# A change to a kernel

A Trainium2 kernel in Tile. Each change is traced through the code before it is run; then its result is given, and at the end why.

## The inputs

From the reference program:

~~~python
kernel_name = 'mk_perceiver_d1_seqx_r2_420c5b'
~~~

The reference program's inputs, by name, type and shape:

~~~text
x: float32 [8, 64, 512]
ctx_1024: float32 [8, 1601, 512]
L0_xattn_Wq: float32 [512, 512]
L0_xattn_Wk: float32 [512, 512]
L0_xattn_Wv: float32 [512, 512]
L0_xattn_gru_wih: float32 [1536, 512]
L0_xattn_gru_whh: float32 [1536, 512]
L0_xattn_gru_bih: float32 [1536]
L0_xattn_gru_bhh: float32 [1536]
L0_xattn_slot_norm_w: float32 [512]
L0_xattn_input_norm_w: float32 [512]
L0_attn_Wqkv: float32 [1536, 512]
L0_attn_bqkv: float32 [1536]
L0_attn_Wo: float32 [512, 512]
L0_attn_bo: float32 [512]
L0_ffn_router_w: float32 [512, 8]
L0_ffn_router_b: float32 [8]
L0_ffn_routed_w1: float32 [8, 512, 256]
L0_ffn_routed_w3: float32 [8, 512, 256]
L0_ffn_routed_w2: float32 [8, 256, 512]
L0_ffn_shared_w1: float32 [2, 512, 256]
L0_ffn_shared_w3: float32 [2, 512, 256]
L0_ffn_shared_w2: float32 [2, 256, 512]
~~~

## The kernel

This version passes the check below.

~~~python
from contextlib import ExitStack
import concourse.bass as bass
import concourse.tile as tile
from concourse import mybir
from concourse.bass import ts
from concourse.masks import make_identity
from concourse._compat import with_exitstack
F32 = mybir.dt.float32
I32 = mybir.dt.int32
AF = mybir.ActivationFunctionType
ALU = mybir.AluOpType
AX = mybir.AxisListType
P = 128
D = 512
DC = D // P
B, S = 8, 64
NPAIR = B * S // P
M = 1601
MT = 12
TAIL = M - MT * P
NMT = MT + 1
ITERS = 3
HEADS, HD = 16, 32
E, E_SH, HF = 8, 2, 256
RSQRT_SEED = 0x5F3759DF
@with_exitstack
def perceiver_kernel(
    ctx: ExitStack,
    tc: tile.TileContext,
    x, ctxp, wq, wk, wv, wihT, whhT, bih, bhh, snw, inw,
    wqkvT, bqkv, woT, bo,
    rw, rb, w1, w3, w2, sw1, sw3, sw2,
    out,
):
    nc = tc.nc
    const = ctx.enter_context(tc.tile_pool(name="const", bufs=1))
    big = ctx.enter_context(tc.tile_pool(name="big", bufs=19))
    tails = ctx.enter_context(tc.tile_pool(name="tails", bufs=2))
    small = ctx.enter_context(tc.tile_pool(name="small", bufs=3))
    ps = ctx.enter_context(tc.tile_pool(name="ps", bufs=8, space=bass.MemoryType.PSUM))
    phase = ctx.enter_context(ExitStack())
    def phase_pool(name):
        phase.close()
        return phase.enter_context(tc.tile_pool(name=name, bufs=1, reuse_waits="tile"))
    def chunk(name):
        return big.tile([P, 2048], F32, tag="chunk", name=name)
    def chunk3(name, a=DC):
        return chunk(name).rearrange("p (a f) -> p a f", a=a)
    def bank(name):
        return ps.tile([P, 512], F32, tag="bank", name=name)
    copies = [0]
    def evacuate(dst, src):
        copies[0] += 1
        if copies[0] % 2:
            nc.vector.tensor_copy(dst, src)
        else:
            nc.scalar.copy(dst, src)
    def rsqrt(dst, v, n, name):
        nc.vector.tensor_scalar(
            dst.bitcast(I32), v.bitcast(I32), 1, None, ALU.logical_shift_right
        )
        nc.vector.tensor_scalar(
            dst.bitcast(I32), dst.bitcast(I32), -1.0, float(RSQRT_SEED), ALU.mult, ALU.add
        )
        t = small.tile([P, 16], F32, tag="newton", name=f"newton_{name}")[:, :n]
        for _ in range(4):
            nc.vector.tensor_mul(t, dst, dst)
            nc.vector.scalar_tensor_tensor(t, t, -0.5, v, ALU.mult, ALU.mult)
            nc.vector.scalar_tensor_tensor(dst, t, 1.5, dst, ALU.add, ALU.mult)
    ident = const.tile([P, P], F32, name="ident")
    make_identity(nc, ident)
    ones = const.tile([P, 1], F32, name="ones")
    nc.gpsimd.memset(ones, 1.0)
    def transpose4(src, name, rows=P):
        pt = bank(f"tr_{name}").rearrange("p (c m) -> p c m", c=DC)
        for c in range(DC):
            nc.tensor.transpose(pt[:, c, :rows], src[:rows, ts(c, P)], ident[:rows, :rows])
        return pt[:, :, :rows]
    xall = const.tile([P, NPAIR, D], F32, name="xall")
    nc.sync.dma_start(xall, x.rearrange("(t p) d -> p t d", p=P))
    def load_w(src, j, name, eng=None):
        t = chunk3(name)
        (eng or nc.scalar).dma_start(
            t, src[:, ts(j, 512)].rearrange("(c p) f -> p c f", p=P)
        )
        return t
    wq_s, wk_s, wv_s = (load_w(w, 0, n) for w, n in ((wq, "wq"), (wk, "wk"), (wv, "wv")))
    snw_s = const.tile([P, DC], F32, name="snw_s")
    inw_s = const.tile([P, DC], F32, name="inw_s")
    with nc.allow_non_contiguous_dma(reason="two short vectors onto partitions"):
        nc.gpsimd.dma_start(snw_s, snw.rearrange("(c p) -> p c", p=P))
        nc.gpsimd.dma_start(inw_s, inw.rearrange("(c p) -> p c", p=P))
    qscale = const.tile([P, DC], F32, name="qscale")
    nc.vector.tensor_scalar_mul(qscale, inw_s, float(D) ** -0.5)
    b_i = const.tile([P, 3 * D], F32, name="b_i")
    b_hn = const.tile([P, D], F32, name="b_hn")
    nc.gpsimd.dma_start(b_i, bih.partition_broadcast(P))
    nc.gpsimd.dma_start(b_hn, bhh[2 * D :].partition_broadcast(P))
    b_h = chunk("b_h")[:, : 2 * D]
    nc.gpsimd.dma_start(b_h, bhh[: 2 * D].partition_broadcast(P))
    nc.vector.tensor_add(b_i[:, : 2 * D], b_i[:, : 2 * D], b_h)
    def matmul4(dst, lhsT, rhs, start=True, stop=True):
        for c in range(DC):
            nc.tensor.matmul(
                dst, lhsT=lhsT(c), rhs=rhs(c),
                start=start and c == 0, stop=stop and c == DC - 1,
            )
    wqk = chunk3("wqk")
    for dc in range(DC):
        pw = bank(f"pwqk_{dc}")
        matmul4(pw, lambda c: wq_s[:, c, ts(dc, P)], lambda c: wk_s[:, c, :])
        nc.vector.tensor_scalar_mul(wqk[:, dc, :], pw, snw_s[:, dc : dc + 1])
    wvi = []
    for j in range(3):
        wih_s = load_w(wihT, j, f"wih_{j}")
        t = chunk3(f"wvi_{j}")
        for dc in range(DC):
            pw = bank(f"pwvi_{j}_{dc}")
            matmul4(pw, lambda c: wv_s[:, c, ts(dc, P)], lambda c: wih_s[:, c, :])
            nc.vector.tensor_scalar_mul(t[:, dc, :], pw, inw_s[:, dc : dc + 1])
        wvi.append(t)
    whh_s = [load_w(whhT, j, f"whh_{j}") for j in range(3)]
    def layernorm(src, name, n=1):
        mv = small.tile([P, NPAIR, 2], F32, tag="mv", name=f"mv_{name}")
        for i in range(n):
            st = small.tile([P, 6], F32, tag="bnst", name=f"bnst_{name}_{i}")
            nc.vector.bn_stats(st, src[:, i, :])
            nc.vector.bn_aggr(mv[:, i, :], st)
        v = small.tile([P, NPAIR], F32, tag="lnv", name=f"lnv_{name}")[:, :n]
        r = small.tile([P, NPAIR], F32, tag="lnr", name=f"lnr_{name}")[:, :n]
        nc.vector.tensor_scalar_add(v, mv[:, :n, 1], 1e-5)
        rsqrt(r, v, n, f"ln_{name}")
        return mv, r
    def normalised(dst, src, mv, r, i):
        nc.vector.tensor_scalar(
            dst, src, mv[:, i, 0:1], r[:, i : i + 1], ALU.subtract, ALU.mult
        )
    mv0, r0 = layernorm(xall, "in", NPAIR)
    work = phase_pool("slot_work")
    for t in range(NPAIR):
        pn, pnT = [], []
        for j in range(2):
            b = 2 * t + j
            rows = ctxp[b, : MT * P, :].rearrange("(p i) d -> p i d", i=MT)
            nat = []
            for k in range(3):
                c = chunk3(f"pn_{b}_{k}")
                nc.sync.dma_start(c, rows[:, 4 * k : 4 * k + 4, :])
                nat += [c[:, i, :] for i in range(4)]
            tl = tails.tile([P, D], F32, tag="tail", name=f"pn_{b}_tail")
            nc.gpsimd.memset(tl, 0.0)
            nc.sync.dma_start(tl[:TAIL, :], ctxp[b, MT * P :, :])
            nat.append(tl)
            ss = small.tile([P, NMT], F32, tag="pss", name=f"pss_{b}", bufs=2)
            for i in range(NMT):
                junk = work.tile([P, D], F32, tag="junk", name=f"junk_{b}_{i}")
                nc.scalar.activation(junk, nat[i], AF.Square, accum_out=ss[:, i : i + 1])
            nc.vector.tensor_scalar(ss, ss, 1.0 / D, 1e-6, ALU.mult, ALU.add)
            ri = small.tile([P, NMT], F32, tag="pri", name=f"pri_{b}", bufs=2)
            rsqrt(ri, ss, NMT, f"p_{b}")
            trT = [chunk3(f"pnT_{b}_{k}") for k in range(3)]
            trT.append(
                tails.tile([P, DC, P], F32, tag="tailT", name=f"pnT_{b}_tail")
            )
            tr = []
            for i in range(NMT):
                nc.vector.tensor_scalar_mul(nat[i], nat[i], ri[:, i : i + 1])
                dst = trT[i // 4][:, :, ts(i % 4, P)]
                evacuate(dst, transpose4(nat[i], f"p_{b}_{i}"))
                tr.append(dst)
            pn.append(nat)
            pnT.append(tr)
        slots = work.tile([P, D], F32, tag="slots", name=f"slots_{t}_0", bufs=2)
        normalised(slots, xall[:, t, :], mv0, r0, t)
        for it in range(ITERS):
            n = f"{t}_{it}"
            ss = small.tile([P, 1], F32, tag="sss", name=f"sss_{n}")
            junk = work.tile([P, D], F32, tag="junk", name=f"junk_{n}")
            nc.scalar.activation(junk, slots, AF.Square, accum_out=ss)
            nc.vector.tensor_scalar(ss, ss, 1.0 / D, 1e-6, ALU.mult, ALU.add)
            ri = small.tile([P, 1], F32, tag="sri", name=f"sri_{n}")
            rsqrt(ri, ss, 1, f"s_{n}")
            sn = work.tile([P, D], F32, tag="nat", name=f"sn_{n}", bufs=2)
            nc.vector.tensor_scalar_mul(sn, slots, ri)
            sT = work.tile([P, DC, P], F32, tag="sT", name=f"sT_{n}")
            nc.scalar.copy(sT, transpose4(slots, f"s_{n}"))
            snT = work.tile([P, DC, P], F32, tag="aT", name=f"snT_{n}", bufs=2)
            nc.vector.tensor_copy(snT, transpose4(sn, f"sn_{n}"))
            pq = bank(f"pq_{n}").rearrange("p (c m) -> p c m", c=DC)
            for dc in range(DC):
                matmul4(
                    pq[:, dc, :], lambda c: wqk[:, c, ts(dc, P)], lambda c: snT[:, c, :]
                )
            qT = work.tile([P, DC, P], F32, tag="qT", name=f"qT_{n}")
            nc.vector.tensor_mul(qT, pq, qscale.unsqueeze(2).to_broadcast([P, DC, P]))
            att = []
            for j in range(2):
                e = work.tile([P, NMT, S], F32, tag="wide", name=f"e_{n}_{j}", bufs=2)
                halves = ((0, 8), (8, NMT))
                scs = []
                for lo, hi in halves:
                    sc = bank(f"sc_{n}_{j}_{lo}").rearrange("p (i k) -> p i k", k=S)
                    for i in range(lo, hi):
                        matmul4(
                            sc[:, i - lo, :],
                            lambda c: pnT[j][i][:, c, :],
                            lambda c: qT[:, c, ts(j, S)],
                        )
                    scs.append(sc)
                mx = small.tile([P, NMT], F32, tag="mx", name=f"mx_{n}_{j}")
                for (lo, hi), sc in zip(halves, scs):
                    nc.vector.reduce_max(mx[:, lo:hi], sc[:, : hi - lo, :], axis=AX.X)
                    nc.vector.tensor_sub(
                        e[:, lo:hi, :], sc[:, : hi - lo, :],
                        mx[:, lo:hi].unsqueeze(2).to_broadcast([P, hi - lo, S]),
                    )
                    nc.scalar.activation(e[:, lo:hi, :], e[:, lo:hi, :], AF.Exp)
                sm = small.tile([P, NMT], F32, tag="sm", name=f"sm_{n}_{j}")
                nc.vector.reduce_sum(sm, e, axis=AX.X)
                nc.vector.reciprocal(sm, sm)
                nc.vector.tensor_mul(e, e, sm.unsqueeze(2).to_broadcast([P, NMT, S]))
                att.append(e)
            pr, pz, phn = (bank(f"{g}_{n}") for g in ("pr", "pz", "phn"))
            for j, pg in enumerate((pr, pz, phn)):
                matmul4(
                    pg, lambda c: sT[:, c, :], lambda c: whh_s[j][:, c, :], stop=j == 2
                )
            pu = bank(f"pu_{n}")
            pc = bank(f"pc_{n}")
            for i in range(NMT):
                k = P if i < MT else TAIL
                for j in range(2):
                    h = slice(j * S, (j + 1) * S)
                    nc.tensor.matmul(
                        pu[h, :], lhsT=att[j][:k, i, :], rhs=pn[j][i][:k, :],
                        start=i == 0, stop=i == MT,
                    )
                    nc.tensor.matmul(
                        pc[h, 0:1], lhsT=att[j][:k, i, :], rhs=ones[:k, :],
                        start=i == 0, stop=i == MT,
                    )
            cs = small.tile([P, 1], F32, tag="cs", name=f"cs_{n}")
            nc.vector.tensor_scalar_add(cs, pc[:, 0:1], 1e-6)
            nc.vector.reciprocal(cs, cs)
            upd = work.tile([P, D], F32, tag="nat", name=f"upd_{n}", bufs=2)
            nc.vector.tensor_scalar_mul(upd, pu, cs)
            uT = work.tile([P, DC, P], F32, tag="aT", name=f"uT_{n}", bufs=2)
            nc.vector.tensor_copy(uT, transpose4(upd, f"u_{n}"))
            pxn = bank(f"pxn_{n}")
            for j, pg in enumerate((pr, pz, pxn)):
                matmul4(
                    pg, lambda c: uT[:, c, :], lambda c: wvi[j][:, c, :], start=j == 2
                )
            rz = work.tile([P, 2, D], F32, tag="wide", name=f"rz_{n}", bufs=2)
            nn = work.tile([P, 2, D], F32, tag="wide", name=f"nn_{n}", bufs=2)
            u, v = nn[:, 0, :], nn[:, 1, :]
            nc.vector.tensor_add(u, phn, b_hn)
            nc.vector.tensor_add(rz[:, 0, :], pr, b_i[:, :D])
            nc.scalar.activation(rz[:, 0, :], rz[:, 0, :], AF.Tanh, scale=0.5)
            nc.vector.tensor_add(rz[:, 1, :], pz, b_i[:, D : 2 * D])
            nc.scalar.activation(rz[:, 1, :], rz[:, 1, :], AF.Tanh, scale=0.5)
            nc.vector.tensor_add(v, pxn, b_i[:, 2 * D :])
            nc.vector.scalar_tensor_tensor(u, rz[:, 0, :], 1.0, u, ALU.add, ALU.mult)
            nc.vector.scalar_tensor_tensor(v, u, 0.5, v, ALU.mult, ALU.add)
            nc.scalar.activation(v, v, AF.Tanh)
            nc.vector.tensor_sub(u, slots, v)
            nc.vector.scalar_tensor_tensor(u, rz[:, 1, :], 1.0, u, ALU.add, ALU.mult)
            slots = work.tile([P, D], F32, tag="slots", name=f"slots_{t}_{it + 1}", bufs=2)
            nc.vector.scalar_tensor_tensor(slots, u, 0.5, v, ALU.mult, ALU.add)
        nc.vector.tensor_add(xall[:, t, :], xall[:, t, :], slots)
    wqkv_s = [load_w(wqkvT, j, f"wqkv_{j}", nc.sync) for j in range(3)]
    wo_s = load_w(woT, 0, "wo", nc.sync)
    bqkv_b = chunk("bqkv_b")
    nc.sync.dma_start(bqkv_b[:, : 3 * D], bqkv.partition_broadcast(P))
    bo_b = bqkv_b[:, 3 * D :]
    nc.sync.dma_start(bo_b, bo.partition_broadcast(P))
    rw_s = const.tile([P, DC, E], F32, name="rw_s")
    nc.sync.dma_start(rw_s, rw.rearrange("(c p) e -> p c e", p=P))
    rb_b = const.tile([P, E], F32, name="rb_b")
    nc.sync.dma_start(rb_b, rb.partition_broadcast(P))
    work = phase_pool("attn_work")
    NI = 8
    A = 4
    scale = float(HD) ** -0.5
    mv1, r1 = layernorm(xall, "att", NPAIR)
    for tp in range(NPAIR // 2):
        psc = [
            bank(f"psc_{tp}_{q}").rearrange("p (i t) -> p i t", t=64) for q in range(4)
        ]
        vn = []
        for h in range(2):
            t = 2 * tp + h
            hx = work.tile([P, D], F32, tag="nat", name=f"ha_{t}")
            normalised(hx, xall[:, t, :], mv1, r1, t)
            hT = work.tile([P, DC, P], F32, tag="aT", name=f"haT_{t}")
            evacuate(hT, transpose4(hx, f"ha_{t}"))
            heads = chunk(f"heads_{t}")
            tr = []
            for j in range(3):
                pp = bank(f"pqkv_{t}_{j}")
                matmul4(pp, lambda c: hT[:, c, :], lambda c: wqkv_s[j][:, c, :])
                nat = work.tile([P, D], F32, tag="junk", name=f"qkv_{t}_{j}", bufs=2)
                nc.vector.tensor_add(nat, pp, bqkv_b[:, ts(j, D)])
                blk = work.tile([P, D], F32, tag="blk", name=f"qkvT_{t}_{j}", bufs=2)
                nc.vector.transpose(blk, nat)
                re = heads[:, ts(j, D)].rearrange("p (i g a) -> p i g a", i=NI, a=A)
                nc.gpsimd.tensor_copy(
                    re.rearrange("p i g a -> p g i a"),
                    blk.rearrange("p (g i a) -> p g i a", g=HEADS, a=A),
                )
                tr.append(re.rearrange("p i g a -> p i (g a)"))
            qT, kT, vT = tr
            for i in range(NI):
                for q in range(4):
                    r = slice(q * 32, (q + 1) * 32)
                    nc.tensor.matmul(
                        psc[q][h * 64 : h * 64 + 64, i, :],
                        lhsT=qT[r, i, :], rhs=kT[r, i, :], start=True, stop=True,
                    )
            pv = bank(f"pv_{t}").rearrange("p (i c) -> p i c", i=4)
            for ip in range(4):
                nc.tensor.transpose(
                    pv[:, ip, :],
                    vT[:, 2 * ip : 2 * ip + 2, :].rearrange("p i s -> p (i s)"),
                    ident,
                )
            v = work.tile([P, 4, P], F32, tag="vn", name=f"vn_{t}", bufs=2)
            evacuate(v, pv)
            vn.append(v)
        po = [
            bank(f"po_{tp}_{par}").rearrange("p (h s) -> p h s", h=2) for par in range(2)
        ]
        for q in range(4):
            mx = small.tile([P, NI], F32, tag="amx", name=f"amx_{tp}_{q}")
            nc.vector.reduce_max(mx, psc[q], axis=AX.X)
            e = work.tile([P, NI, 64], F32, tag="ae", name=f"ae_{tp}_{q}", bufs=2)
            nc.vector.tensor_sub(e, psc[q], mx.unsqueeze(2).to_broadcast([P, NI, 64]))
            nc.scalar.activation(e, e, AF.Exp, scale=scale)
            sm = small.tile([P, NI], F32, tag="asm", name=f"asm_{tp}_{q}")
            nc.vector.reduce_sum(sm, e, axis=AX.X)
            nc.vector.reciprocal(sm, sm)
            nc.vector.tensor_mul(e, e, sm.unsqueeze(2).to_broadcast([P, NI, 64]))
            pt = bank(f"pat_{tp}_{q}").rearrange("p (i s) -> p i s", i=4)
            for ip in range(4):
                nc.tensor.transpose(
                    pt[:, ip, :],
                    e[:, 2 * ip : 2 * ip + 2, :].rearrange("p i s -> p (i s)"),
                    ident,
                )
            eT = work.tile([P, 4, P], F32, tag="aeT", name=f"aeT_{tp}_{q}", bufs=2)
            evacuate(eT, pt)
            for ip in range(4):
                for h in range(2):
                    for par in range(2):
                        r = slice(par * 64, par * 64 + 64)
                        nc.tensor.matmul(
                            po[par][q * 32 : q * 32 + 32, h, ts(ip, 64)],
                            lhsT=vn[h][r, ip, ts(q, 32)],
                            rhs=eT[r, ip, ts(h, 64)],
                            start=True, stop=True,
                        )
        for h in range(2):
            t = 2 * tp + h
            oT = work.tile([P, HEADS, 4, 2, A], F32, tag="junk", name=f"oT_{t}", bufs=2)
            for par in range(2):
                nc.vector.tensor_copy(
                    oT[:, :, :, par, :].rearrange("p g i a -> p i g a"),
                    po[par][:, h, :].rearrange("p (i g a) -> p i g a", i=4, a=A),
                )
            on = work.tile([P, D], F32, tag="nat", name=f"on_{t}")
            nc.vector.transpose(on, oT.rearrange("p g i r a -> p (g i r a)"))
            onT = work.tile([P, DC, P], F32, tag="aT", name=f"onT_{t}")
            evacuate(onT, transpose4(on, f"on_{t}"))
            pp = bank(f"pwo_{t}")
            matmul4(pp, lambda c: onT[:, c, :], lambda c: wo_s[:, c, :])
            nc.gpsimd.tensor_add(xall[:, t, :], xall[:, t, :], bo_b)
            nc.vector.tensor_add(xall[:, t, :], pp, xall[:, t, :])
    work = phase_pool("ffn_work")
    NT = NPAIR * P
    hT = chunk3("hT")
    lg = small.tile([P, NPAIR, E], F32, tag="lg", name="lg", bufs=1)
    mv2, r2 = layernorm(xall, "ffn", NPAIR)
    for t in range(NPAIR):
        hx = work.tile([P, D], F32, tag="nat", name=f"hf_{t}")
        normalised(hx, xall[:, t, :], mv2, r2, t)
        evacuate(hT[:, :, ts(t, P)], transpose4(hx, f"hf_{t}"))
        pl = bank(f"pl_{t}")
        matmul4(pl[:, :E], lambda c: hT[:, c, ts(t, P)], lambda c: rw_s[:, c, :])
        nc.vector.tensor_add(lg[:, t, :], pl[:, :E], rb_b)
    def e_tile(name):
        return small.tile([P, NPAIR, E], F32, tag=name, name=name, bufs=1)
    def row(name):
        return small.tile([P, NPAIR], F32, tag=name, name=name, bufs=1)
    def wide(v):
        return v.unsqueeze(2).to_broadcast([P, NPAIR, E])
    rank = e_tile("rank")
    for e in range(E):
        nc.gpsimd.memset(rank[:, :, e : e + 1], float(E - e))
    hot, top = [], []
    left = lg
    for i in range(2):
        m = row(f"top{i}")
        nc.vector.reduce_max(m, left, axis=AX.X)
        o = e_tile(f"hot{i}")
        nc.vector.tensor_tensor(o, left, wide(m), ALU.is_equal)
        nc.vector.tensor_mul(o, o, rank)
        first = row(f"first{i}")
        nc.vector.reduce_max(first, o, axis=AX.X)
        nc.vector.tensor_tensor(o, o, wide(first), ALU.is_equal)
        hot.append(o)
        top.append(m)
        if i == 0:
            left = e_tile("left")
            nc.vector.scalar_tensor_tensor(left, o, -3.0e38, lg, ALU.mult, ALU.add)
    g1, g2 = row("g1"), row("g2")
    nc.vector.tensor_sub(g2, top[1], top[0])
    nc.scalar.activation(g2, g2, AF.Exp)
    nc.vector.tensor_scalar_add(g1, g2, 1.0)
    nc.vector.reciprocal(g1, g1)
    nc.vector.tensor_mul(g2, g2, g1)
    gates = e_tile("gates")
    nc.vector.tensor_mul(gates, hot[0], wide(g1))
    nc.vector.tensor_mul(hot[1], hot[1], wide(g2))
    nc.vector.tensor_add(gates, gates, hot[1])
    HC = HF // P
    experts = [(sw1, sw3, sw2, [0, 1], None)]
    experts += [(w1, w3, w2, [e], e) for e in range(E)]
    for wa, wb, wc, which, gate in experts:
        hidden = []
        for e in which:
            n = f"{'s' if gate is None else 'r'}{e}"
            up = chunk(f"up_{n}").rearrange("p (w c f) -> p w c f", w=2, c=DC)
            nc.sync.dma_start(up[:, 0], wa[e].rearrange("(c p) f -> p c f", p=P))
            nc.sync.dma_start(up[:, 1], wb[e].rearrange("(c p) f -> p c f", p=P))
            dn = chunk(f"dn_{n}")
            down = dn[:, :1024].rearrange("p (c f) -> p c f", c=HC)
            g = dn[:, 1024:].rearrange("p (c f) -> p c f", c=HC)
            nc.sync.dma_start(down, wc[e].rearrange("(c p) f -> p c f", p=P))
            for hc in range(HC):
                pa, pb = bank(f"pa_{n}_{hc}"), bank(f"pb_{n}_{hc}")
                matmul4(pa, lambda c: up[:, 0, c, ts(hc, P)], lambda c: hT[:, c, :])
                matmul4(pb, lambda c: up[:, 1, c, ts(hc, P)], lambda c: hT[:, c, :])
                th = work.tile([P, NT], F32, tag="ae", name=f"th_{n}_{hc}", bufs=2)
                nc.scalar.activation(th, pa, AF.Tanh, scale=0.5)
                nc.vector.scalar_tensor_tensor(th, th, 1.0, pa, ALU.add, ALU.mult)
                nc.vector.scalar_tensor_tensor(
                    g[:, hc, :], th, 0.5, pb, ALU.mult, ALU.mult
                )
                hidden.append((g[:, hc, :], down[:, hc, :]))
        for t in range(NPAIR):
            py = bank(f"py_{n}_{t}")
            for i, (g, down) in enumerate(hidden):
                nc.tensor.matmul(
                    py, lhsT=g[:, ts(t, P)], rhs=down,
                    start=i == 0, stop=i == len(hidden) - 1,
                )
            if gate is None:
                nc.vector.tensor_add(xall[:, t, :], py, xall[:, t, :])
            else:
                nc.vector.scalar_tensor_tensor(
                    xall[:, t, :], py, gates[:, t, gate : gate + 1], xall[:, t, :],
                    ALU.mult, ALU.add,
                )
            if gate == E - 1:
                nc.scalar.dma_start(out[ts(t, P), :], xall[:, t, :])
def kernel(**inputs):
    import numpy as np
    import concourse.bacc as bacc
    from concourse.bass_utils import run_bass_kernel_spmd as run
    given = {k: np.asarray(v) for k, v in inputs.items()}
    xa = {k[len("L0_xattn_"):]: v for k, v in given.items() if k.startswith("L0_xattn_")}
    at = {k[len("L0_attn_"):]: v for k, v in given.items() if k.startswith("L0_attn_")}
    ff = {k[len("L0_ffn_"):]: v for k, v in given.items() if k.startswith("L0_ffn_")}
    def by_kind(w):
        return np.moveaxis(w.reshape(HEADS, 3, HD, -1), 1, 0).reshape(w.shape)
    arrays = {
        "x": given["x"].reshape(B * S, D),
        "ctxp": given["ctx_1024"],
        "wq": xa["Wq"], "wk": xa["Wk"], "wv": xa["Wv"],
        "wihT": xa["gru_wih"].T, "whhT": xa["gru_whh"].T,
        "bih": xa["gru_bih"], "bhh": xa["gru_bhh"],
        "snw": xa["slot_norm_w"], "inw": xa["input_norm_w"],
        "wqkvT": by_kind(at["Wqkv"]).T, "bqkv": by_kind(at["bqkv"]),
        "woT": at["Wo"].T, "bo": at["bo"],
        "rw": ff["router_w"], "rb": ff["router_b"],
        "w1": ff["routed_w1"], "w3": ff["routed_w3"], "w2": ff["routed_w2"],
        "sw1": ff["shared_w1"], "sw3": ff["shared_w3"], "sw2": ff["shared_w2"],
    }
    arrays = {k: np.ascontiguousarray(v) for k, v in arrays.items()}
    nc = bacc.Bacc("TRN2", target_bir_lowering=False, num_devices=1)
    args = [
        nc.dram_tensor(f"in_{k}", v.shape, mybir.dt.from_np(v.dtype), kind="ExternalInput").ap()
        for k, v in arrays.items()
    ]
    out = nc.dram_tensor("out", (B * S, D), F32, kind="ExternalOutput").ap()
    with tile.TileContext(nc) as tc:
        perceiver_kernel(tc, *args, out)
    r = run(nc, [{f"in_{k}": v for k, v in arrays.items()}], core_ids=[0])
    return np.asarray(r.results[0]["out"]).reshape(B, S, D)
~~~

## The check

Each version is built for the chip and then run in the instruction-level simulator with its race detector on. The run must end, and the outputs must be finite and agree with the reference within bounds. A version can fail by a data race, a semaphore race, a deadlock, NaN or inf, wrong values, a read of memory that it has not written, or a refusal by the build. The simulator fills memory that was never written with NaN and refuses most reads of bytes that still belong to an earlier tile. Tile gives a tile its slot at its first write; tiles of one tag take their slots in the order in which the code first writes them, while other ready work may be reordered; a deadlock over slots is found when the kernel is built.

## Change 1, to the kernel above

~~~diff
--- before.py
+++ after.py
@@ -23,6 +23,9 @@
 HEADS, HD = 16, 32
 E, E_SH, HF = 8, 2, 256
 RSQRT_SEED = 0x5F3759DF
+GROUPS = ((0, 384), (384, 768), (768, 1152), (1152, M))
+GW = max(hi - lo for lo, hi in GROUPS)
+NATW = D + 1
 @with_exitstack
 def perceiver_kernel(
     ctx: ExitStack,
@@ -34,20 +37,24 @@
 ):
     nc = tc.nc
     const = ctx.enter_context(tc.tile_pool(name="const", bufs=1))
-    big = ctx.enter_context(tc.tile_pool(name="big", bufs=19))
-    tails = ctx.enter_context(tc.tile_pool(name="tails", bufs=2))
+    big = ctx.enter_context(tc.tile_pool(name="big", bufs=1))
     small = ctx.enter_context(tc.tile_pool(name="small", bufs=3))
-    ps = ctx.enter_context(tc.tile_pool(name="ps", bufs=8, space=bass.MemoryType.PSUM))
+    ps = ctx.enter_context(tc.tile_pool(name="ps", bufs=4, space=bass.MemoryType.PSUM))
+    dram = ctx.enter_context(
+        tc.tile_pool(name="dram", bufs=1, space=bass.MemoryType.DRAM)
+    )
     phase = ctx.enter_context(ExitStack())
     def phase_pool(name):
         phase.close()
         return phase.enter_context(tc.tile_pool(name=name, bufs=1, reuse_waits="tile"))
-    def chunk(name):
-        return big.tile([P, 2048], F32, tag="chunk", name=name)
-    def chunk3(name, a=DC):
-        return chunk(name).rearrange("p (a f) -> p a f", a=a)
-    def bank(name):
-        return ps.tile([P, 512], F32, tag="bank", name=name)
+    SLOTS = {"w": (7, 2048), "nat": (6, 4 * NATW), "ctxT": (4, DC * GW)}
+    def chunk(name, tag="w"):
+        bufs, width = SLOTS[tag]
+        return big.tile([P, width], F32, tag=tag, name=name, bufs=bufs)
+    def chunk3(name, tag="w", a=DC):
+        return chunk(name, tag)[:, :2048].rearrange("p (a f) -> p a f", a=a)
+    def bank(name, tag="ring"):
+        return ps.tile([P, 512], F32, tag=tag, name=name)
     copies = [0]
     def evacuate(dst, src):
         copies[0] += 1
@@ -62,29 +69,32 @@
         nc.vector.tensor_scalar(
             dst.bitcast(I32), dst.bitcast(I32), -1.0, float(RSQRT_SEED), ALU.mult, ALU.add
         )
-        t = small.tile([P, 16], F32, tag="newton", name=f"newton_{name}")[:, :n]
+        t = small.tile([P, 2 * NMT], F32, tag="newton", name=f"newton_{name}")[:, :n]
         for _ in range(4):
             nc.vector.tensor_mul(t, dst, dst)
             nc.vector.scalar_tensor_tensor(t, t, -0.5, v, ALU.mult, ALU.mult)
             nc.vector.scalar_tensor_tensor(dst, t, 1.5, dst, ALU.add, ALU.mult)
     ident = const.tile([P, P], F32, name="ident")
     make_identity(nc, ident)
-    ones = const.tile([P, 1], F32, name="ones")
-    nc.gpsimd.memset(ones, 1.0)
-    def transpose4(src, name, rows=P):
-        pt = bank(f"tr_{name}").rearrange("p (c m) -> p c m", c=DC)
+    def transpose4(src, name, rows=P, tag="ring"):
+        pt = bank(f"tr_{name}", tag).rearrange("p (c m) -> p c m", c=DC)
         for c in range(DC):
             nc.tensor.transpose(pt[:, c, :rows], src[:rows, ts(c, P)], ident[:rows, :rows])
         return pt[:, :, :rows]
     xall = const.tile([P, NPAIR, D], F32, name="xall")
-    nc.sync.dma_start(xall, x.rearrange("(t p) d -> p t d", p=P))
-    def load_w(src, j, name, eng=None):
-        t = chunk3(name)
-        (eng or nc.scalar).dma_start(
-            t, src[:, ts(j, 512)].rearrange("(c p) f -> p c f", p=P)
-        )
+    def queue(dst, src):
+        tc.keep_in_program_order(nc.sync.dma_start(dst, src))
+    def load_w(src, j, name, eng=None, dst=None):
+        t = chunk3(name) if dst is None else dst
+        issue = eng if eng is queue else eng.dma_start
+        issue(t, src[:, ts(j, 512)].rearrange("(c p) f -> p c f", p=P))
         return t
-    wq_s, wk_s, wv_s = (load_w(w, 0, n) for w, n in ((wq, "wq"), (wk, "wk"), (wv, "wv")))
+    setup = phase_pool("setup")
+    def temp_w(name):
+        return setup.tile([P, DC, D], F32, tag=name, name=name)
+    wq_s = load_w(wq, 0, "wq", nc.scalar, chunk3("wq", "nat"))
+    wk_s = load_w(wk, 0, "wk", nc.sync, chunk3("wk", "nat"))
+    wv_s = load_w(wv, 0, "wv", nc.scalar, temp_w("wv"))
     snw_s = const.tile([P, DC], F32, name="snw_s")
     inw_s = const.tile([P, DC], F32, name="inw_s")
     with nc.allow_non_contiguous_dma(reason="two short vectors onto partitions"):
@@ -92,13 +102,6 @@
         nc.gpsimd.dma_start(inw_s, inw.rearrange("(c p) -> p c", p=P))
     qscale = const.tile([P, DC], F32, name="qscale")
     nc.vector.tensor_scalar_mul(qscale, inw_s, float(D) ** -0.5)
-    b_i = const.tile([P, 3 * D], F32, name="b_i")
-    b_hn = const.tile([P, D], F32, name="b_hn")
-    nc.gpsimd.dma_start(b_i, bih.partition_broadcast(P))
-    nc.gpsimd.dma_start(b_hn, bhh[2 * D :].partition_broadcast(P))
-    b_h = chunk("b_h")[:, : 2 * D]
-    nc.gpsimd.dma_start(b_h, bhh[: 2 * D].partition_broadcast(P))
-    nc.vector.tensor_add(b_i[:, : 2 * D], b_i[:, : 2 * D], b_h)
     def matmul4(dst, lhsT, rhs, start=True, stop=True):
         for c in range(DC):
             nc.tensor.matmul(
@@ -107,19 +110,19 @@
             )
     wqk = chunk3("wqk")
     for dc in range(DC):
-        pw = bank(f"pwqk_{dc}")
+        pw = bank(f"pwqk_{dc}", ("ring", "gate")[dc % 2])
         matmul4(pw, lambda c: wq_s[:, c, ts(dc, P)], lambda c: wk_s[:, c, :])
         nc.vector.tensor_scalar_mul(wqk[:, dc, :], pw, snw_s[:, dc : dc + 1])
     wvi = []
     for j in range(3):
-        wih_s = load_w(wihT, j, f"wih_{j}")
+        wih_s = load_w(wihT, j, f"wih_{j}", (nc.sync, nc.scalar)[j % 2], temp_w(f"wih_{j}"))
         t = chunk3(f"wvi_{j}")
         for dc in range(DC):
-            pw = bank(f"pwvi_{j}_{dc}")
+            pw = bank(f"pwvi_{j}_{dc}", ("ring", "gate")[dc % 2])
             matmul4(pw, lambda c: wv_s[:, c, ts(dc, P)], lambda c: wih_s[:, c, :])
             nc.vector.tensor_scalar_mul(t[:, dc, :], pw, inw_s[:, dc : dc + 1])
         wvi.append(t)
-    whh_s = [load_w(whhT, j, f"whh_{j}") for j in range(3)]
+    nc.sync.dma_start(xall, x.rearrange("(t p) d -> p t d", p=P))
     def layernorm(src, name, n=1):
         mv = small.tile([P, NPAIR, 2], F32, tag="mv", name=f"mv_{name}")
         for i in range(n):
@@ -136,148 +139,229 @@
             dst, src, mv[:, i, 0:1], r[:, i : i + 1], ALU.subtract, ALU.mult
         )
     mv0, r0 = layernorm(xall, "in", NPAIR)
-    work = phase_pool("slot_work")
-    for t in range(NPAIR):
-        pn, pnT = [], []
+    kept = [
+        [
+            dram.tile([P, DC * (hi - lo)], F32, name=f"kept_{b}_{g}")
+            for g, (lo, hi) in enumerate(GROUPS)
+        ]
+        for b in range(B)
+    ]
+    rms_of, inv_of = {}, {}
+    def load_rows(t, name):
+        rows = []
+        for j in range(2):
+            rows.append([])
+        for k in range(3):
+            for j in range(2):
+                b = 2 * t + j
+                c = chunk(f"pn_{b}_{k}_{name}", "nat").rearrange("p (a f) -> p a f", a=4)
+                src = ctxp[b, : MT * P, :].rearrange("(p i) d -> p i d", i=MT)
+                queue(c[:, :, :D], src[:, 4 * k : 4 * k + 4, :])
+                rows[j] += [(c, i) for i in range(4)]
         for j in range(2):
             b = 2 * t + j
-            rows = ctxp[b, : MT * P, :].rearrange("(p i) d -> p i d", i=MT)
-            nat = []
+            tl = big.tile([P, 1, NATW], F32, tag="tail", name=f"tail_{b}_{name}", bufs=2)
+            queue(tl[:TAIL, 0, :D], ctxp[b, MT * P :, :])
+            rows[j].append((tl, 0))
+        return rows
+    def set_rms(t, rows):
+        for j in range(2):
             for k in range(3):
-                c = chunk3(f"pn_{b}_{k}")
-                nc.sync.dma_start(c, rows[:, 4 * k : 4 * k + 4, :])
-                nat += [c[:, i, :] for i in range(4)]
-            tl = tails.tile([P, D], F32, tag="tail", name=f"pn_{b}_tail")
-            nc.gpsimd.memset(tl, 0.0)
-            nc.sync.dma_start(tl[:TAIL, :], ctxp[b, MT * P :, :])
-            nat.append(tl)
-            ss = small.tile([P, NMT], F32, tag="pss", name=f"pss_{b}", bufs=2)
-            for i in range(NMT):
-                junk = work.tile([P, D], F32, tag="junk", name=f"junk_{b}_{i}")
-                nc.scalar.activation(junk, nat[i], AF.Square, accum_out=ss[:, i : i + 1])
-            nc.vector.tensor_scalar(ss, ss, 1.0 / D, 1e-6, ALU.mult, ALU.add)
-            ri = small.tile([P, NMT], F32, tag="pri", name=f"pri_{b}", bufs=2)
-            rsqrt(ri, ss, NMT, f"p_{b}")
-            trT = [chunk3(f"pnT_{b}_{k}") for k in range(3)]
-            trT.append(
-                tails.tile([P, DC, P], F32, tag="tailT", name=f"pnT_{b}_tail")
+                nc.gpsimd.tensor_copy(
+                    rows[j][4 * k][0][:, :, D], rms_of[t][:, 4 * k : 4 * k + 4, j]
+                )
+            nc.gpsimd.tensor_copy(
+                rows[j][MT][0][:TAIL, :, D], rms_of[t][:TAIL, MT : MT + 1, j]
             )
-            tr = []
-            for i in range(NMT):
-                nc.vector.tensor_scalar_mul(nat[i], nat[i], ri[:, i : i + 1])
-                dst = trT[i // 4][:, :, ts(i % 4, P)]
-                evacuate(dst, transpose4(nat[i], f"p_{b}_{i}"))
-                tr.append(dst)
-            pn.append(nat)
-            pnT.append(tr)
-        slots = work.tile([P, D], F32, tag="slots", name=f"slots_{t}_0", bufs=2)
-        normalised(slots, xall[:, t, :], mv0, r0, t)
-        for it in range(ITERS):
-            n = f"{t}_{it}"
-            ss = small.tile([P, 1], F32, tag="sss", name=f"sss_{n}")
-            junk = work.tile([P, D], F32, tag="junk", name=f"junk_{n}")
-            nc.scalar.activation(junk, slots, AF.Square, accum_out=ss)
-            nc.vector.tensor_scalar(ss, ss, 1.0 / D, 1e-6, ALU.mult, ALU.add)
-            ri = small.tile([P, 1], F32, tag="sri", name=f"sri_{n}")
-            rsqrt(ri, ss, 1, f"s_{n}")
-            sn = work.tile([P, D], F32, tag="nat", name=f"sn_{n}", bufs=2)
-            nc.vector.tensor_scalar_mul(sn, slots, ri)
-            sT = work.tile([P, DC, P], F32, tag="sT", name=f"sT_{n}")
-            nc.scalar.copy(sT, transpose4(slots, f"s_{n}"))
-            snT = work.tile([P, DC, P], F32, tag="aT", name=f"snT_{n}", bufs=2)
-            nc.vector.tensor_copy(snT, transpose4(sn, f"sn_{n}"))
-            pq = bank(f"pq_{n}").rearrange("p (c m) -> p c m", c=DC)
-            for dc in range(DC):
-                matmul4(
-                    pq[:, dc, :], lambda c: wqk[:, c, ts(dc, P)], lambda c: snT[:, c, :]
-                )
-            qT = work.tile([P, DC, P], F32, tag="qT", name=f"qT_{n}")
-            nc.vector.tensor_mul(qT, pq, qscale.unsqueeze(2).to_broadcast([P, DC, P]))
-            att = []
+    def prepare(t):
+        rows = load_rows(t, "a")
+        ss = small.tile([P, NMT, 2], F32, tag="pss", name=f"pss_{t}", bufs=4)
+        nc.gpsimd.memset(ss, 0.0)
+        cols = []
+        for j in range(2):
+            cols.append([None] * len(GROUPS))
+        for g, (lo, hi) in enumerate(GROUPS):
             for j in range(2):
-                e = work.tile([P, NMT, S], F32, tag="wide", name=f"e_{n}_{j}", bufs=2)
-                halves = ((0, 8), (8, NMT))
-                scs = []
-                for lo, hi in halves:
-                    sc = bank(f"sc_{n}_{j}_{lo}").rearrange("p (i k) -> p i k", k=S)
-                    for i in range(lo, hi):
-                        matmul4(
-                            sc[:, i - lo, :],
-                            lambda c: pnT[j][i][:, c, :],
-                            lambda c: qT[:, c, ts(j, S)],
-                        )
-                    scs.append(sc)
-                mx = small.tile([P, NMT], F32, tag="mx", name=f"mx_{n}_{j}")
-                for (lo, hi), sc in zip(halves, scs):
-                    nc.vector.reduce_max(mx[:, lo:hi], sc[:, : hi - lo, :], axis=AX.X)
-                    nc.vector.tensor_sub(
-                        e[:, lo:hi, :], sc[:, : hi - lo, :],
-                        mx[:, lo:hi].unsqueeze(2).to_broadcast([P, hi - lo, S]),
+                b = 2 * t + j
+                ct = chunk(f"pT_{b}_{g}_a", "ctxT")[:, : DC * (hi - lo)]
+                c3 = ct.rearrange("p (c m) -> p c m", c=DC)
+                for i in range(lo // P, (hi + P - 1) // P):
+                    k = P if i < MT else TAIL
+                    src = rows[j][i][0][:k, rows[j][i][1], :D]
+                    junk = work.tile([P, D], F32, tag="junk", name=f"junk_{b}_{i}")
+                    nc.scalar.activation(
+                        junk[:k], src, AF.Square, accum_out=ss[:k, i, j : j + 1]
                     )
-                    nc.scalar.activation(e[:, lo:hi, :], e[:, lo:hi, :], AF.Exp)
-                sm = small.tile([P, NMT], F32, tag="sm", name=f"sm_{n}_{j}")
-                nc.vector.reduce_sum(sm, e, axis=AX.X)
-                nc.vector.reciprocal(sm, sm)
-                nc.vector.tensor_mul(e, e, sm.unsqueeze(2).to_broadcast([P, NMT, S]))
-                att.append(e)
-            pr, pz, phn = (bank(f"{g}_{n}") for g in ("pr", "pz", "phn"))
-            for j, pg in enumerate((pr, pz, phn)):
-                matmul4(
-                    pg, lambda c: sT[:, c, :], lambda c: whh_s[j][:, c, :], stop=j == 2
-                )
-            pu = bank(f"pu_{n}")
-            pc = bank(f"pc_{n}")
-            for i in range(NMT):
-                k = P if i < MT else TAIL
+                    evacuate(
+                        c3[:, :, i * P - lo : i * P - lo + k],
+                        transpose4(src, f"p_{b}_{i}", k, "gate"),
+                    )
+                queue(kept[b][g], ct)
+                cols[j][g] = c3
+        v = small.tile([P, NMT, 2], F32, tag="pv", name=f"pv_{t}", bufs=2)
+        nc.vector.tensor_scalar(v, ss, 1.0 / D, 1e-6, ALU.mult, ALU.add)
+        ri = const.tile([P, NMT, 2], F32, name=f"inv_{t}")
+        flat = "p i j -> p (i j)"
+        rsqrt(ri.rearrange(flat), v.rearrange(flat), 2 * NMT, f"p_{t}")
+        rms = const.tile([P, NMT, 2], F32, name=f"rms_{t}")
+        nc.vector.tensor_mul(rms, v, ri)
+        inv_of[t], rms_of[t] = ri, rms
+        return rows, cols
+    def load_columns(t, name):
+        cols = [[], []]
+        for g, (lo, hi) in enumerate(GROUPS):
+            for j in range(2):
+                ct = chunk(f"pT_{2 * t + j}_{g}_{name}", "ctxT")[:, : DC * (hi - lo)]
+                queue(ct, kept[2 * t + j][g])
+                cols[j].append(ct.rearrange("p (c m) -> p c m", c=DC))
+        return cols
+    whh_s = [load_w(whhT, j, f"whh_{j}", nc.scalar) for j in range(3)]
+    b_i = const.tile([P, 3 * D], F32, name="b_i")
+    b_hn = const.tile([P, D], F32, name="b_hn")
+    nc.gpsimd.dma_start(b_i, bih.partition_broadcast(P))
+    nc.gpsimd.dma_start(b_hn, bhh[2 * D :].partition_broadcast(P))
+    b_h = setup.tile([P, 2 * D], F32, tag="b_h", name="b_h")
+    nc.gpsimd.dma_start(b_h, bhh[: 2 * D].partition_broadcast(P))
+    nc.vector.tensor_add(b_i[:, : 2 * D], b_i[:, : 2 * D], b_h)
+    work = phase_pool("slot_work")
+    slots_of, sT_of = {}, {}
+    def attend(t, it, cols):
+        n = f"{t}_{it}"
+        slots = slots_of[t]
+        sT = work.tile([P, DC, P], F32, tag="sT", name=f"sT_{n}", bufs=2)
+        nc.vector.tensor_copy(sT, transpose4(slots, f"s_{n}"))
+        sT_of[t] = sT
+        ss = small.tile([P, 1], F32, tag="sss", name=f"sss_{n}")
+        junk = work.tile([P, D], F32, tag="junk", name=f"junk_{n}")
+        nc.scalar.activation(junk, slots, AF.Square, accum_out=ss)
+        nc.vector.tensor_scalar(ss, ss, 1.0 / D, 1e-6, ALU.mult, ALU.add)
+        ri = small.tile([P, 1], F32, tag="sri", name=f"sri_{n}")
+        pq = bank(f"pq_{n}")
+        matmul4(pq, lambda c: sT[:, c, :], lambda c: wqk[:, c, :])
+        q = work.tile([P, D], F32, tag="nat", name=f"q_{n}", bufs=2)
+        nc.scalar.copy(q, pq)
+        rsqrt(ri, ss, 1, f"s_{n}")
+        qT = work.tile([P, DC, P], F32, tag="qT", name=f"qT_{n}")
+        nc.vector.tensor_mul(
+            qT, transpose4(q, f"q_{n}"), qscale.unsqueeze(2).to_broadcast([P, DC, P])
+        )
+        raw = work.tile([P, NMT * P], F32, tag="wide", name=f"raw_{n}", bufs=3)
+        nc.gpsimd.memset(raw[:, M:], 0.0)
+        for g, (lo, hi) in enumerate(GROUPS):
+            sc = bank(f"sc_{n}_{g}")[:, : hi - lo]
+            for c in range(DC):
                 for j in range(2):
-                    h = slice(j * S, (j + 1) * S)
                     nc.tensor.matmul(
-                        pu[h, :], lhsT=att[j][:k, i, :], rhs=pn[j][i][:k, :],
+                        sc[j * S : (j + 1) * S, :],
+                        lhsT=qT[:, c, ts(j, S)], rhs=cols[j][g][:, c, :],
+                        start=c == 0, stop=c == DC - 1,
+                    )
+            nc.scalar.mul(raw[:, lo:hi], sc, ri)
+        e = work.tile([P, NMT * P], F32, tag="wide", name=f"e_{n}", bufs=3)
+        mx = small.tile([P, 2 * NMT], F32, tag="mx", name=f"mx_{n}")
+        sm = small.tile([P, 2 * NMT], F32, tag="sm", name=f"sm_{n}")
+        inv = inv_of[t].rearrange("p i j -> p (i j)")
+        for lo in range(0, NMT, 4):
+            hi = min(lo + 4, NMT)
+            pt = bank(f"tr_e_{n}_{lo}")[:, : (hi - lo) * P]
+            for i in range(lo, hi):
+                nc.tensor.transpose(pt[:, ts(i - lo, P)], raw[:, ts(i, P)], ident)
+            r, w = slice(2 * lo, 2 * hi), 2 * (hi - lo)
+            def rows3(v):
+                return v.rearrange("p (r k) -> p r k", k=S)
+            def wide(v):
+                return v[:, r].unsqueeze(2).to_broadcast([P, w, S])
+            ee = rows3(e[:, lo * P : hi * P])
+            nc.vector.reduce_max(mx[:, r], rows3(pt), axis=AX.X)
+            nc.vector.tensor_sub(ee, rows3(pt), wide(mx))
+            nc.vector.tensor_mul(ee, ee, wide(inv))
+            nc.scalar.activation(ee, ee, AF.Exp)
+            nc.vector.reduce_sum(sm[:, r], ee, axis=AX.X)
+            nc.vector.reciprocal(sm[:, r], sm[:, r])
+            nc.vector.tensor_mul(sm[:, r], sm[:, r], inv[:, r])
+            nc.vector.tensor_mul(ee, ee, wide(sm))
+        return e.rearrange("p (i k) -> p i k", k=P)
+    def update(t, it, e, rows):
+        n = f"{t}_{it}"
+        slots, sT = slots_of[t], sT_of[t]
+        set_rms(t, rows)
+        H = D // 2
+        pa, pb = bank(f"pu_{n}_a"), bank(f"pu_{n}_b")
+        for i in range(NMT):
+            k = P if i < MT else TAIL
+            for dst, cs in ((pa[:, :H], slice(0, H)), (pb[:, : H + 1], slice(H, NATW))):
+                for j in range(2):
+                    c, a = rows[j][i]
+                    nc.tensor.matmul(
+                        dst[j * S : (j + 1) * S, :],
+                        lhsT=e[:k, i, ts(j, S)], rhs=c[:k, a, cs],
                         start=i == 0, stop=i == MT,
                     )
-                    nc.tensor.matmul(
-                        pc[h, 0:1], lhsT=att[j][:k, i, :], rhs=ones[:k, :],
-                        start=i == 0, stop=i == MT,
-                    )
-            cs = small.tile([P, 1], F32, tag="cs", name=f"cs_{n}")
-            nc.vector.tensor_scalar_add(cs, pc[:, 0:1], 1e-6)
-            nc.vector.reciprocal(cs, cs)
-            upd = work.tile([P, D], F32, tag="nat", name=f"upd_{n}", bufs=2)
-            nc.vector.tensor_scalar_mul(upd, pu, cs)
-            uT = work.tile([P, DC, P], F32, tag="aT", name=f"uT_{n}", bufs=2)
-            nc.vector.tensor_copy(uT, transpose4(upd, f"u_{n}"))
-            pxn = bank(f"pxn_{n}")
-            for j, pg in enumerate((pr, pz, pxn)):
-                matmul4(
-                    pg, lambda c: uT[:, c, :], lambda c: wvi[j][:, c, :], start=j == 2
-                )
-            rz = work.tile([P, 2, D], F32, tag="wide", name=f"rz_{n}", bufs=2)
-            nn = work.tile([P, 2, D], F32, tag="wide", name=f"nn_{n}", bufs=2)
-            u, v = nn[:, 0, :], nn[:, 1, :]
-            nc.vector.tensor_add(u, phn, b_hn)
-            nc.vector.tensor_add(rz[:, 0, :], pr, b_i[:, :D])
-            nc.scalar.activation(rz[:, 0, :], rz[:, 0, :], AF.Tanh, scale=0.5)
-            nc.vector.tensor_add(rz[:, 1, :], pz, b_i[:, D : 2 * D])
-            nc.scalar.activation(rz[:, 1, :], rz[:, 1, :], AF.Tanh, scale=0.5)
-            nc.vector.tensor_add(v, pxn, b_i[:, 2 * D :])
-            nc.vector.scalar_tensor_tensor(u, rz[:, 0, :], 1.0, u, ALU.add, ALU.mult)
-            nc.vector.scalar_tensor_tensor(v, u, 0.5, v, ALU.mult, ALU.add)
-            nc.scalar.activation(v, v, AF.Tanh)
-            nc.vector.tensor_sub(u, slots, v)
-            nc.vector.scalar_tensor_tensor(u, rz[:, 1, :], 1.0, u, ALU.add, ALU.mult)
-            slots = work.tile([P, D], F32, tag="slots", name=f"slots_{t}_{it + 1}", bufs=2)
-            nc.vector.scalar_tensor_tensor(slots, u, 0.5, v, ALU.mult, ALU.add)
-        nc.vector.tensor_add(xall[:, t, :], xall[:, t, :], slots)
-    wqkv_s = [load_w(wqkvT, j, f"wqkv_{j}", nc.sync) for j in range(3)]
-    wo_s = load_w(woT, 0, "wo", nc.sync)
+        pr, pz, phn, pxn = (bank(f"{g}_{n}", "gate") for g in ("pr", "pz", "phn", "pxn"))
+        for j, pg in enumerate((pr, pz, phn)):
+            matmul4(
+                pg, lambda c: sT[:, c, :], lambda c: whh_s[j][:, c, :], stop=j == 2
+            )
+        cs = small.tile([P, 1], F32, tag="cs", name=f"cs_{n}")
+        nc.vector.tensor_scalar_add(cs, pb[:, H : H + 1], 1e-6)
+        nc.vector.reciprocal(cs, cs)
+        upd = work.tile([P, D], F32, tag="nat", name=f"upd_{n}", bufs=2)
+        nc.vector.tensor_scalar_mul(upd[:, :H], pa[:, :H], cs)
+        nc.scalar.mul(upd[:, H:], pb[:, :H], cs)
+        uT = work.tile([P, DC, P], F32, tag="uT", name=f"uT_{n}")
+        nc.vector.tensor_copy(uT, transpose4(upd, f"u_{n}"))
+        for j, pg in enumerate((pr, pz, pxn)):
+            matmul4(
+                pg, lambda c: uT[:, c, :], lambda c: wvi[j][:, c, :], start=j == 2
+            )
+        r, z, u, v = (
+            work.tile([P, D], F32, tag=f"gate_{g}", name=f"{g}_{n}") for g in "rzuv"
+        )
+        nc.vector.tensor_add(u, phn, b_hn)
+        nc.vector.tensor_add(r, pr, b_i[:, :D])
+        nc.scalar.activation(r, r, AF.Tanh, scale=0.5)
+        nc.vector.tensor_add(z, pz, b_i[:, D : 2 * D])
+        nc.scalar.activation(z, z, AF.Tanh, scale=0.5)
+        nc.vector.tensor_add(v, pxn, b_i[:, 2 * D :])
+        nc.vector.scalar_tensor_tensor(u, r, 1.0, u, ALU.add, ALU.mult)
+        nc.vector.scalar_tensor_tensor(v, u, 0.5, v, ALU.mult, ALU.add)
+        nc.scalar.activation(v, v, AF.Tanh)
+        nc.vector.tensor_sub(u, slots, v)
+        nc.vector.scalar_tensor_tensor(u, z, 1.0, u, ALU.add, ALU.mult)
+        new = work.tile([P, D], F32, tag="slots", name=f"slots_{t}_{it + 1}", bufs=4)
+        nc.vector.scalar_tensor_tensor(new, u, 0.5, v, ALU.mult, ALU.add)
+        slots_of[t] = new
+        if it == ITERS - 1:
+            nc.gpsimd.tensor_add(xall[:, t, :], xall[:, t, :], new)
+    for pair in range(0, NPAIR, 2):
+        both = (pair, pair + 1)
+        for t in both:
+            slots_of[t] = work.tile([P, D], F32, tag="slots", name=f"slots_{t}_0", bufs=4)
+            normalised(slots_of[t], xall[:, t, :], mv0, r0, t)
+        for it in range(ITERS):
+            att, rows = {}, {}
+            for t in both:
+                if it == 0:
+                    rows[t], cols = prepare(t)
+                else:
+                    cols = load_columns(t, str(it))
+                att[t] = attend(t, it, cols)
+            for t in both:
+                if it:
+                    rows[t] = load_rows(t, str(it))
+                update(t, it, att[t], rows[t])
+    wqkv_s = [
+        load_w(wqkvT, j, f"wqkv_{j}", queue, chunk3(f"wqkv_{j}", "nat")) for j in range(3)
+    ]
+    wo_s = load_w(woT, 0, "wo", queue, chunk3("wo", "nat"))
     bqkv_b = chunk("bqkv_b")
-    nc.sync.dma_start(bqkv_b[:, : 3 * D], bqkv.partition_broadcast(P))
+    queue(bqkv_b[:, : 3 * D], bqkv.partition_broadcast(P))
     bo_b = bqkv_b[:, 3 * D :]
-    nc.sync.dma_start(bo_b, bo.partition_broadcast(P))
+    queue(bo_b, bo.partition_broadcast(P))
     rw_s = const.tile([P, DC, E], F32, name="rw_s")
-    nc.sync.dma_start(rw_s, rw.rearrange("(c p) e -> p c e", p=P))
+    queue(rw_s, rw.rearrange("(c p) e -> p c e", p=P))
     rb_b = const.tile([P, E], F32, name="rb_b")
-    nc.sync.dma_start(rb_b, rb.partition_broadcast(P))
+    queue(rb_b, rb.partition_broadcast(P))
     work = phase_pool("attn_work")
     NI = 8
     A = 4
@@ -285,7 +369,7 @@
     mv1, r1 = layernorm(xall, "att", NPAIR)
     for tp in range(NPAIR // 2):
         psc = [
-            bank(f"psc_{tp}_{q}").rearrange("p (i t) -> p i t", t=64) for q in range(4)
+            bank(f"psc_{tp}_{q}", "gate").rearrange("p (i t) -> p i t", t=64) for q in range(4)
         ]
         vn = []
         for h in range(2):
@@ -429,15 +513,17 @@
         hidden = []
         for e in which:
             n = f"{'s' if gate is None else 'r'}{e}"
-            up = chunk(f"up_{n}").rearrange("p (w c f) -> p w c f", w=2, c=DC)
-            nc.sync.dma_start(up[:, 0], wa[e].rearrange("(c p) f -> p c f", p=P))
-            nc.sync.dma_start(up[:, 1], wb[e].rearrange("(c p) f -> p c f", p=P))
+            up = chunk(f"up_{n}", "nat")[:, :2048].rearrange(
+                "p (w c f) -> p w c f", w=2, c=DC
+            )
+            queue(up[:, 0], wa[e].rearrange("(c p) f -> p c f", p=P))
+            queue(up[:, 1], wb[e].rearrange("(c p) f -> p c f", p=P))
             dn = chunk(f"dn_{n}")
             down = dn[:, :1024].rearrange("p (c f) -> p c f", c=HC)
             g = dn[:, 1024:].rearrange("p (c f) -> p c f", c=HC)
-            nc.sync.dma_start(down, wc[e].rearrange("(c p) f -> p c f", p=P))
+            queue(down, wc[e].rearrange("(c p) f -> p c f", p=P))
             for hc in range(HC):
-                pa, pb = bank(f"pa_{n}_{hc}"), bank(f"pb_{n}_{hc}")
+                pa, pb = bank(f"pa_{n}_{hc}"), bank(f"pb_{n}_{hc}", "gate")
                 matmul4(pa, lambda c: up[:, 0, c, ts(hc, P)], lambda c: hT[:, c, :])
                 matmul4(pb, lambda c: up[:, 1, c, ts(hc, P)], lambda c: hT[:, c, :])
                 th = work.tile([P, NT], F32, tag="ae", name=f"th_{n}_{hc}", bufs=2)
@@ -448,7 +534,7 @@
                 )
                 hidden.append((g[:, hc, :], down[:, hc, :]))
         for t in range(NPAIR):
-            py = bank(f"py_{n}_{t}")
+            py = bank(f"py_{n}_{t}", ("ring", "gate")[t % 2])
             for i, (g, down) in enumerate(hidden):
                 nc.tensor.matmul(
                     py, lhsT=g[:, ts(t, P)], rhs=down,
~~~

### Trace

1. The hunks in order.
- Constants: `GROUPS`, `GW` = max(384, 384, 384, 449) = 449, `NATW` = 513.
- Pools: `big` becomes tags w 7 × 2048, nat 6 × 2052, ctxT 4 × 1796, plus tail × 2. PSUM `bufs=4` with tags ring and gate. A new DRAM pool.
- `newton` widens to 26, `ones` goes, `transpose4` gains a tag, and `queue` adds program-ordered sync DMAs.
- Weight setup: `wq`, `wk` go in nat, and `wv`, `wih` in a `setup` phase pool. Biases move later, `b_h` into `setup`.
- The slot phase is split into `load_rows`, `set_rms`, `prepare`, `load_columns`, `attend` and `update`, run over pairs of t.
- Later phases: weights move to nat, and some banks to gate.

2. Does SBUF still hold it? Count per partition, padded to 32 B.
- `big`: 7×8192 + 6×8224 + 4×7200 + 2×2080 = 57344 + 49344 + 28800 + 4160 = 139648.
- `const`: 512 + 8192 + 96 + 6144 + 2048 + 8×128 + 128 + 32 = 18176.
- `small`: newton 384, four layernorm tags 384, pss 512, pv 256, sss and sri 192, mx and sm 768, cs 96, amx and asm 192, lg 128, five expert tiles 640, six rows 192: 3744.
- `slot_work`: junk 2048, sT 4096, nat 4096, qT 2048, wide 3×6656 = 19968, uT 2048, gates 8192, slots 8192: 50688.

The sum is 212256. The Trainium skill's SBUF page puts about 208 KiB = 212992 as usable. It fits with a few hundred bytes over. The `setup` pool needs only 4×8192 + 4096 = 36864 and closes before `slot_work` opens.

3. PSUM: two tags of four one-bank slots give 8 banks. `sc` is 449 columns at most, and `pb` uses 257. Each fits 512. The two j halves of `sc`, `pa` and `pb` write partitions 0–63 and 64–127, different quadrants, so a `start` in one half clears no bits of the other half. That agrees with the zero region on the skill's PSUM page.

4. Is the new algebra equal to the old? `pq` is now slot-major with the same `wqk`. The slot factor `ri` moves to `nc.scalar.mul(raw[:, lo:hi], sc, ri)`, one value per slot partition. The context factor comes after the max in `nc.vector.tensor_mul(ee, ee, wide(inv))`; it is positive, so the max is the same element. Flat index 2i + j matches the row order of `rows3(pt)`. The factor enters again through `sm`, so unscaled rows can be used in `update`. Column D holds `rms = v * ri`, whose product with `inv` is 1, so `pb[:, H]` is the old `pc`. The values agree.

5. Are unwritten bytes read? The tail has 65 rows. `src` is sliced `[:k]` and `set_rms` fills `[:TAIL, :, D]`. `update` reads `c[:k, a, cs]`, inside that. `raw[:, M:]` gets 63 zeros, and `ss` is zeroed before partial accumulators. Tail partitions of `inv` come out near 1000, finite. Column D of full chunks is filled by `set_rms` before the matmuls of `update`. No NaN source appears here.

6. Context columns: `prepare` makes 8 ctxT tiles for one t with 4 slots, while `cols` is read later in `attend`. Can tile 5 be written? pT for g = 2, j = 0 needs the slot of g = 0, j = 0, freed when `sc_{n}_0` has been computed. That matmul needs `qT`, which depends on slots and ring banks and not on the remaining columns. The transposes in `prepare` use gate, so a stalled gate tile does not block ring. The squares and the `newton_p` tile need rows only. The scheduler can bring `attend` forward, so this ring of waits opens.

7. The same question for nat. Run the first pair, it = 0, t = 0. `prepare(0)` calls `load_rows(0, "a")`: for k = 0, 1, 2 and j = 0, 1 it takes `chunk(..., "nat")`, six tiles. `wq` and `wk` are finished after `wqk`, so all six slots are obtainable. The two tail slots are taken as well. The rows are returned: `rows[t], cols = prepare(t)`. Their last reader is `update(0, 0, ...)`, through `rhs=c[:k, a, cs]`.

8. Next trip, t = 1 in the same first loop, before any `update`. `prepare(1)` calls `load_rows(1, "a")` and wants six more nat tiles and two more tails. SLOTS gives `"nat": (6, 4 * NATW)`, and tail has `bufs=2`. The pair needs 12 and 4. So the first DMA into `pn_2_0_a` must wait until `pn_0_0_a` is released, that is, until the `pu_0_0_a` and `pu_0_0_b` matmuls that read it have run.

9. Can `update(0, 0)` be reordered ahead of `prepare(1)` and `attend(1)`? It needs `e` of t = 0, available after `attend(0)`, and `rows[0]`, in place. By data alone it is ready. But its destination is `bank(f"pu_{n}_a")`, tag ring. Earlier in the code, `attend(1)` first writes ring tiles `tr_s_1_0`, `pq_1_0`, `tr_q_1_0`, `sc_1_0_0` to `sc_1_0_3` and four `tr_e_1_0_*`. Tiles of one tag are first written in code order, so `pu_0_0_a` comes after `sc_1_0_0`.

10. What does `sc_1_0_0` need? `rhs=cols[j][g][:, c, :]` of t = 1, written by `evacuate(...)` from `transpose4(src, ..., "gate")`, whose `src` is a row of `pn_2_0_a`. Thus:
- `pn_2_0_a` waits for release of `pn_0_0_a`;
- that waits for the matmuls into `pu_0_0_a`;
- that waits, by ring order, for `sc_1_0_0`;
- that waits for columns made from `pn_2_0_a`.

The cycle is closed. More ring banks being free does not matter, since order and not count holds `pu_0_0_a` back.

11. Is there an escape? For it = 1, 2 the code loads rows inside the update loop (`if it: rows[t] = load_rows(...)`), so six slots suffice there. At it = 0 no reload exists and `rows[0]` is the very tile set that `update` reads, so it cannot be freed early. The tails repeat the same cycle with 2 slots against 4. `keep_in_program_order`'s body is not printed; it can only add order.

12. Remaining places, briefly. Attention holds four gate banks `psc` while ring serves `pqkv`, `pat` and two `po`: enough. FFN uses ring `pa`, gate `pb`, and `py` on both. Whether untagged `const` and DRAM tiles in loops get distinct tags from their names is not shown by the printed lines.

13. Weighing: space fits by a small margin, and the arithmetic and tail reads hold. The nat shortage in the first pair exists on every schedule that keeps tag order, and it is met while the schedule is made, before any simulation. The forecast is a deadlock over slots found at build.

Verdict before the run: it deadlocks (chance of passing: 4 in 100).

### Result

The version deadlocked.

~~~text
DeadlockException: Deadlock detected!
Tile pn_2_0_a_678 (needed by I-679, InstDMACopy from kernel.py::86) is waiting for a slot of tag 'nat' of pool 'big' (bufs=6); all of that tag's slots are held by pn_0_0_a_281, pn_0_1_a_285, pn_0_2_a_289, pn_1_0_a_283, pn_1_1_a_287, pn_1_2_a_291.
If the tiles on a line above must be live at the same time, raise bufs= for their tag or give some of them another tag.
  line 582, in kernel: with tile.TileContext(nc) as tc:
~~~

## Trying a fix

Steps 8 to 10 found it: `pn_2_0_a` waits while `pn_0_*_a` and `pn_1_*_a` hold all six `nat` slots until `update(0, 0)`, placed behind `attend(1)`. Rows must be released after `prepare`; reloading at `it == 0` also cures the tails, and needs no additional SBUF.

~~~diff
--- before.py
+++ after.py
@@ -207,5 +207,5 @@
         nc.vector.tensor_mul(rms, v, ri)
         inv_of[t], rms_of[t] = ri, rms
-        return rows, cols
+        return cols
     def load_columns(t, name):
         cols = [[], []]
@@ -343,11 +343,10 @@
             for t in both:
                 if it == 0:
-                    rows[t], cols = prepare(t)
+                    cols = prepare(t)
                 else:
                     cols = load_columns(t, str(it))
                 att[t] = attend(t, it, cols)
             for t in both:
-                if it:
-                    rows[t] = load_rows(t, str(it))
+                rows[t] = load_rows(t, str(it))
                 update(t, it, att[t], rows[t])
     wqkv_s = [
~~~

The `_a` rows are now last read by the squares and transposes of `prepare`, so t = 1 gets its six `nat` and two `tail` slots without any update. Each update then reloads its rows under the new name suffix 0, as the later iterations do. Space is unchanged. The risk is a second fault hidden behind the first, such as the tags of untagged `const` tiles or the order of the queued DMAs against the `ctxT` slots. Chance of passing: 85 in 100.

The patched version passed the check.

The run confirms that the patched order builds and passes the check; it was not run on a chip. The patch cures the fault for the check. It gives up carrying the rows of `prepare` into the first `update`: at `it == 0`, six `nat` and two tail loads per t are made again. "Rows must be released after `prepare`" is too strong: placing `update(0, 0)` before `prepare(1)` would release them too.

## Why change 1 failed

The deciding rule, stated in the check, is that tiles of one tag are first written in code order. A tile whose last reader writes a later tile of another tag is therefore held until the earlier tiles of that tag can be written. Before the change, each t ran all its `ITERS` and every `update` ahead of the next t's loads, so those loads waited only for readers placed before them in the code.

On a chip. The build stops while the instructions are being ordered, so no program exists and nothing reaches a chip.

The trace in hindsight. The forecast was right. Steps 8 to 10 decided it, and they hold. The message confirms the wanted tile and its holders; the ring leg it does not print.

The space total of step 2 holds when recounted, and the patched version leaves it unchanged.

The tail shortage of step 11, 4 tiles against 2, is not in the patched version, which no longer carries rows from `prepare` to `update`. Step 12 left the untagged `const` and DRAM tiles open; the patched version keeps them, `name=f"rms_{t}"` among them, and passes, so they bring no failure there. Step 11 left `keep_in_program_order` open as unprinted; the finding does not need it.

To carry over. When a change runs two units' first halves before either second half, count the tiles that stay live from one to the other against `bufs` of their tag. Then check whether the reader that frees them writes a tile of a tag that the second unit must write first.
